# A change to a kernel

A Trainium2 kernel in Tile for eight cores. Each change is traced through the code before it is run; then its result is given, and at the end why.

## The inputs

From the reference program:

~~~python
kernel_name = 'mk_adaln_ffn_d1_seqx_r8_5de5d0'
~~~

The reference program's inputs, by name, type and shape, before any split over the cores:

~~~text
x: bfloat16 [32, 32, 256]
cond_2048: bfloat16 [32, 256]
L0_cond_ada_w: bfloat16 [256, 1536]
L0_cond_ada_b: bfloat16 [1536]
L0_cond_qkv_w: bfloat16 [256, 6144]
L0_cond_qkv_b: bfloat16 [6144]
L0_cond_out_w: bfloat16 [2048, 256]
L0_cond_out_b: bfloat16 [256]
L0_cond_ffn_w1: bfloat16 [256, 1024]
L0_cond_ffn_b1: bfloat16 [1024]
L0_cond_ffn_w2: bfloat16 [1024, 256]
L0_cond_ffn_b2: bfloat16 [256]
L0_ffn_w1: bfloat16 [1024, 256]
L0_ffn_g1: bfloat16 [256]
L0_ffn_w2: bfloat16 [1024, 256]
L0_ffn_g2: bfloat16 [256]
L0_ffn_w3: bfloat16 [256, 1024]
L0_ffn_g3: bfloat16 [1024]
~~~

## The kernel

This version passes the check below.

~~~python
from concourse import mybir
import concourse.bass as bass
BF = mybir.dt.bfloat16
F16 = mybir.dt.float16
F32 = mybir.dt.float32
ALU = mybir.AluOpType
ACT = mybir.ActivationFunctionType
AX = mybir.AxisListType
ENG = mybir.EngineType
CORES = ("core_a", "core_b", "hbm")
ATANH_HALF = 0.5493061443340549
MAGIC = 1536.0
GROUPS = [list(range(8))]
LN_TABLES = "natural_log_exp_and_others"
def input_shard_spec():
    return {
        "x": (CORES, None, None),
        "cond_2048": (CORES, None),
        "L0_ffn_w1": (CORES, None),
        "L0_ffn_w2": (CORES, None),
        "L0_ffn_w3": (None, CORES),
    }
def kernel(tc, ins, outs):
    nc = tc.nc
    with (
        tc.sbuf_pool(name="sb", bufs=1) as sb,
        tc.psum_pool(name="ps", bufs=1) as ps,
        tc.manual_schedule(engines={ENG.PE, ENG.DVE, ENG.Activation, ENG.Pool, ENG.SP}),
    ):
        body(tc, nc, ins, outs[0], sb, ps)
def body(tc, nc, ins, out, sb, ps):
    P = 128
    DH_SCALE = 128 ** -0.5
    V, A, G, T, SP = nc.vector, nc.scalar, nc.gpsimd, nc.tensor, nc.sync
    def flat(ap):
        return ap.rearrange("p a b -> p (a b)")
    def mm(n=512, dt=F32, name="mm"):
        return ps.tile([P, n], dt, name=name, tag="mm", bufs=6)
    cond = sb.tile([P, 256], BF, name="cond")
    SP.dma_start(out=cond[:], in_=ins["cond_2048"][:, :].unsqueeze(1).to_broadcast([4, 32, 256]))
    x_t = sb.tile([P, 256], BF, name="x_t")
    ada_w = sb.tile([P, 2, 1536], BF, name="ada_w")
    ada_src = ins["L0_cond_ada_w"].rearrange("(k p) n -> p k n", p=P)
    def load_ada(a, b):
        SP.dma_start(out=ada_w[:, :, a:b], in_=ada_src[:, :, a:b])
    load_ada(256, 512)
    load_ada(0, 256)
    qvb = sb.tile([48, P], BF, name="qvb")
    SP.dma_start(out=qvb[:], in_=ins["L0_cond_qkv_b"].rearrange("(r d) -> r d", d=P))
    wqk = [sb.tile([P, 2, 2, 512], BF, name=f"wqk{g}") for g in range(4)]
    wv = [sb.tile([P, 2, 512], BF, name=f"wv{g}") for g in range(4)]
    qkv_src = ins["L0_cond_qkv_w"].rearrange("(k p) (j n) -> p k j n", p=P, j=3)
    wsh = sb.tile([P, 3, 256], BF, name="wsh")
    for g in range(4):
        for j in range(2):
            SP.dma_start(out=wqk[g][:, :, j, :], in_=qkv_src[:, :, j, g * 512:(g + 1) * 512])
    for g in range(4):
        SP.dma_start(out=wv[g][:], in_=qkv_src[:, :, 2, g * 512:(g + 1) * 512])
    wo = [sb.tile([P, 4, 256], BF, name=f"wo{g}") for g in range(4)]
    wo_src = ins["L0_cond_out_w"].rearrange("(h p) n -> p h n", p=P)
    for g in range(4):
        SP.dma_start(out=wo[g][:], in_=wo_src[:, g * 4:(g + 1) * 4, :])
    SP.dma_start(out=wsh[:, 0, :], in_=ins["L0_ffn_w1"][:, :])
    SP.dma_start(out=wsh[:, 1, :], in_=ins["L0_ffn_w2"][:, :])
    SP.dma_start(out=wsh[:, 2, :].rearrange("p (a h) -> p a h", a=2), in_=ins["L0_ffn_w3"].rearrange("(a p) h -> p a h", p=P))
    load_ada(512, 1024)
    load_ada(1024, 1536)
    wf1 = sb.tile([P, 2, 1024], BF, name="wf1")
    wf2 = sb.tile([P, 8, 256], BF, name="wf2")
    gb = sb.tile([P, 2, 256], BF, name="gb")
    g3b = sb.tile([P, 1024], BF, name="g3b")
    SP.dma_start(out=wf1[:], in_=ins["L0_cond_ffn_w1"].rearrange("(k p) n -> p k n", p=P))
    def load_rest():
        SP.dma_start(out=wf2[:], in_=ins["L0_cond_ffn_w2"].rearrange("(k p) n -> p k n", p=P))
        SP.dma_start(out=gb[:, 0, :], in_=ins["L0_ffn_g1"][:].partition_broadcast(P))
        SP.dma_start(out=gb[:, 1, :], in_=ins["L0_ffn_g2"][:].partition_broadcast(P))
        SP.dma_start(out=g3b[:], in_=ins["L0_ffn_g3"][:].partition_broadcast(P))
    A.preload_act_table_set(LN_TABLES)
    rows = sb.tile([1, 1536 + 256 + 1024 + 256], BF, name="rows")
    adab, outb, b1r, b2r = (rows[:, a:b] for a, b in ((0, 1536), (1536, 1792), (1792, 2816), (2816, 3072)))
    G.dma_start(out=x_t[:], in_=ins["x"].rearrange("b t d -> (b t) d"))
    ident = sb.tile([P, P], BF, name="ident")
    V.memset(ident[:], 0.0)
    G.affine_select(out=ident[:], in_=ident[:], pattern=[[-1, P]], compare_op=ALU.not_equal, fill=1.0, base=0, channel_multiplier=1)
    G.dma_start(out=adab, in_=ins["L0_cond_ada_b"][:].unsqueeze(0))
    junk_w = sb.tile([P, 512], BF, name="junk_w")
    V.memset(junk_w[:], 0.0)
    ones_row = sb.tile([1, P], BF, name="ones_row")
    V.memset(ones_row[:], 1.0)
    eps = sb.tile([P, 3], F32, name="eps")
    V.memset(eps[:, 0:1], 1e-6)
    V.memset(eps[:, 1:2], 1e-8)
    V.memset(eps[:, 2:3], 14.054527699)
    mhalf = sb.tile([P, 1], F32, name="mhalf")
    V.memset(mhalf[:], -0.5)
    ones_mat = sb.tile([P, P], F32, name="ones_mat")
    V.memset(ones_mat[:], 1.0)
    G.dma_start(out=outb, in_=ins["L0_cond_out_b"][:].unsqueeze(0))
    b1c = sb.tile([4, 2, P], BF, name="b1c")
    G.dma_start(out=b1c[:], in_=ins["L0_cond_ffn_b1"].rearrange("(c r d) -> r c d", c=2, d=P))
    G.dma_start(out=b2r, in_=ins["L0_cond_ffn_b2"][:].unsqueeze(0))
    ident16 = sb.tile([P, P], F16, name="ident16")
    G.tensor_copy(out=ident16[:], in_=ident[:])
    chunk_sel = sb.tile([4, 512], BF, name="chunk_sel")
    G.memset(chunk_sel[:], 1.0)
    G.affine_select(out=chunk_sel[:], in_=chunk_sel[:], pattern=[[1, 512]], compare_op=ALU.is_ge, fill=0.0, base=0, channel_multiplier=-P)
    G.affine_select(out=chunk_sel[:], in_=chunk_sel[:], pattern=[[-1, 512]], compare_op=ALU.is_ge, fill=0.0, base=P - 1, channel_multiplier=P)
    bd = sb.tile([P, 16, P], BF, name="bd")
    G.memset(bd[:], 0.0)
    junk_ps = ps.tile([P, 512], F32, name="junk_ps", tag="junk", bufs=1)
    def warm(n, cols=128):
        for _ in range(n):
            T.matmul(junk_ps[:, 0:cols], junk_w[:, 0:128], junk_w[:, 0:cols], start=True, stop=True)
    def ln_stats(src, tag):
        st = sb.tile([P, 6], F32, name=f"st{tag}")
        mv = sb.tile([P, 2], F32, name=f"mv{tag}")
        V.bn_stats(out=st[:], in_=src)
        V.bn_aggr(out=mv[:], in_=st[:])
        return mv
    def rsqrt(src, which, tag, bias=None):
        l = sb.tile([P, 1], F32, name=f"lnv{tag}")
        A.activation(out=l[:], in_=src, func=ACT.Ln, bias=eps[:, which:which + 1])
        r = sb.tile([P, 1], F32, name=f"rstd{tag}")
        if bias is None:
            A.activation(out=r[:], in_=l[:], func=ACT.Exp, scale=-0.5)
        else:
            A.activation(out=r[:], in_=l[:], func=ACT.Exp, scale=-0.5, bias=bias)
        return r
    def transposed(m, tag):
        tp = mm(256, BF, name=f"modps{tag}")
        for k in range(2):
            T.transpose(tp[:, k * P:(k + 1) * P], m[:, k * P:(k + 1) * P], ident[:])
        mT = sb.tile([P, 2, P], BF, name=f"modT{tag}")
        V.tensor_copy(out=flat(mT[:]), in_=tp[:])
        return mT
    warm(4, 512)
    cps = mm(256, BF, name="cps")
    for k in range(2):
        T.transpose(cps[:, k * P:(k + 1) * P], cond[:, k * P:(k + 1) * P], ident[:])
    condT = sb.tile([P, 2, P], BF, name="condT")
    A.copy(out=flat(condT[:]), in_=cps[:])
    mv1 = ln_stats(x_t[:], "1")
    rstd1 = rsqrt(mv1[:, 1:2], 0, "1")
    xn = sb.tile([P, 256], BF, name="xn")
    V.tensor_scalar(out=xn[:], in0=x_t[:], scalar1=mv1[:, 0:1], scalar2=rstd1[:], op0=ALU.subtract, op1=ALU.mult)
    warm(1, 512)
    def ada_bias(a, b):
        pa = mm(b - a, name=f"adaps{a}")
        T.matmul(pa[:], ones_row[:], adab[:, a:b], start=True, stop=False)
        return pa
    def ada_main(pa, a, b):
        for k in range(2):
            T.matmul(pa[:], condT[:, k, :], ada_w[:, k, a:b], start=False, stop=(k == 1))
    def ada_part(a, b):
        pa = ada_bias(a, b)
        ada_main(pa, a, b)
        return pa
    scale1 = ada_bias(256, 512)
    shift1 = ada_bias(0, 256)
    ada_main(scale1, 256, 512)
    ada_main(shift1, 0, 256)
    modt = sb.tile([P, 256], F32, name="modt1")
    V.scalar_tensor_tensor(out=modt[:], in0=scale1[:], scalar=1.0, in1=xn[:], op0=ALU.add, op1=ALU.mult)
    mod = sb.tile([P, 256], BF, name="mod1")
    V.tensor_tensor(out=mod[:], in0=modt[:], in1=shift1[:], op=ALU.add)
    warm(2)
    bps = mm(48, BF, name="bps")
    T.transpose(bps[:], qvb[:], ident[0:48, 0:48])
    qvbT = sb.tile([P, 48], F32, name="qvbT")
    A.copy(out=qvbT[:], in_=bps[:])
    warm(4)
    x1T = transposed(mod, "1")
    warm(3)
    asum = sb.tile([P, 3], F32, name="asum")
    asq = sb.tile([P, 256], BF, name="asq")
    asum_all = sb.tile([P, 8, 3], F32, name="asum_all")
    q_sb = sb.tile([P, 16, P], BF, name="q_sb")
    k_sb = sb.tile([P, 16, P], BF, name="k_sb")
    v_sb = sb.tile([P, 16, P], BF, name="v_sb")
    aT = sb.tile([P, 16, P], BF, name="aT")
    S = {}
    e_in = sb.tile([P, 16, 32], F32, name="e_in")
    e_out = sb.tile([P, 16, 32], BF, name="e_out")
    p_sb = sb.tile([P, 16, 32], BF, name="p_sb")
    pT = sb.tile([P, 16, 32], BF, name="pT")
    smax = sb.tile([P, 16], F32, name="smax")
    ssum = sb.tile([P, 16], F32, name="ssum")
    rsum = sb.tile([P, 16], F32, name="rsum")
    def proj_qk(g):
        hs = slice(g * 4, (g + 1) * 4)
        for j, dst in enumerate((q_sb, k_sb)):
            pp = mm(name=f"qk{g}{j}")
            for h in range(4):
                for k in range(2):
                    T.matmul(pp[:, h * P:(h + 1) * P], wqk[g][:, k, j, h * P:(h + 1) * P], x1T[:, k, :], start=(k == 0), stop=(k == 1))
            if j == 0:
                V.tensor_tensor(
                    out=dst[:, hs, :], in0=pp[:].rearrange("p (h t) -> p h t", h=4),
                    in1=qvbT[:, hs].unsqueeze(2).to_broadcast([P, 4, P]), op=ALU.add)
            else:
                A.copy(out=flat(dst[:, hs, :]), in_=pp[:])
    def scores(g):
        c = g // 2
        if g % 2 == 0:
            S[c] = mm(256, name=f"S{c}")
        for i in range(4):
            h = g * 4 + i
            for b in range(4):
                r = slice(b * 32, (b + 1) * 32)
                T.matmul(S[c][r, (h % 8) * 32:(h % 8) * 32 + 32], q_sb[:, h, r], k_sb[:, h, r], start=True, stop=True)
    def s_view(c):
        return S[c][:].rearrange("p (h s) -> p h s", h=8)
    def soft_max(c):
        hs = slice(c * 8, c * 8 + 8)
        V.tensor_reduce(out=smax[:, hs], in_=s_view(c), axis=AX.X, op=ALU.max)
    def soft_exp(c):
        hs = slice(c * 8, c * 8 + 8)
        V.tensor_tensor(out=e_in[:, hs, :], in0=s_view(c), in1=smax[:, hs].unsqueeze(2).to_broadcast([P, 8, 32]), op=ALU.subtract)
        A.activation(out=flat(e_out[:, hs, :]), in_=flat(e_in[:, hs, :]), func=ACT.Exp, scale=DH_SCALE)
    def soft_norm(c, eng):
        hs = slice(c * 8, c * 8 + 8)
        V.tensor_reduce(out=ssum[:, hs], in_=e_out[:, hs, :], axis=AX.X, op=ALU.add)
        V.reciprocal(out=rsum[:, hs], in_=ssum[:, hs])
        eng.tensor_tensor(out=p_sb[:, hs, :], in0=e_out[:, hs, :], in1=rsum[:, hs].unsqueeze(2).to_broadcast([P, 8, 32]), op=ALU.mult)
    def soft_t(c, engs):
        hs = slice(c * 8, c * 8 + 8)
        V.transpose(out=flat(pT[:, hs, :]), in_=flat(p_sb[:, hs, :]))
        for b in range(4):
            r = slice(b * 32, (b + 1) * 32)
            engs[b].tensor_copy(out=bd[r, hs, r], in_=pT[r, hs, :])
    def proj_v(g):
        pv = mm(name=f"v{g}")
        for k in range(2):
            T.matmul(pv[:], x1T[:, k, :], wv[g][:, k, :], start=(k == 0), stop=(k == 1))
        A.copy(out=flat(v_sb[:, g * 4:(g + 1) * 4, :]), in_=pv[:])
    def attend(g, on_act):
        po = mm(name=f"o{g}")
        for i in range(4):
            h = g * 4 + i
            T.matmul(po[:, i * P:(i + 1) * P], v_sb[:, h, :], bd[:, h, :], start=True, stop=True)
        n = 4 - on_act
        if n:
            V.tensor_tensor(
                out=aT[:, g * 4:g * 4 + n, :], in0=po[:, 0:n * P].rearrange("p (h t) -> p h t", h=n),
                in1=qvbT[:, 32 + g * 4:32 + g * 4 + n].unsqueeze(2).to_broadcast([P, n, P]), op=ALU.add)
        for i in range(n, 4):
            h = g * 4 + i
            A.activation(out=aT[:, h, :], in_=po[:, i * P:(i + 1) * P], func=ACT.Identity, bias=qvbT[:, 32 + h:33 + h])
    acc = ps.tile([P, 256], F32, name="acc", tag="acc", bufs=1)
    def out_proj(g):
        for h in range(g * 4, g * 4 + 4):
            T.matmul(acc[:], aT[:, h, :], wo[g][:, h % 4, :], start=False, stop=(h == 15))
    proj_qk(0)
    proj_qk(1)
    scores(0)
    proj_qk(2)
    scores(1)
    soft_max(0)
    proj_qk(3)
    soft_exp(0)
    scores(2)
    proj_v(0)
    scores(3)
    soft_norm(0, G)
    soft_max(1)
    soft_exp(1)
    proj_v(1)
    soft_t(0, (V, V, G, G))
    proj_v(2)
    proj_v(3)
    attend(0, 4)
    soft_norm(1, V)
    soft_t(1, (V, V, V, G))
    attend(1, 0)
    T.matmul(acc[:], ones_row[:], outb, start=True, stop=False)
    attend(2, 0)
    attend(3, 2)
    out_proj(0)
    out_proj(1)
    for i in range(3):
        A.activation(out=asq[:], in_=wsh[:, i, :], func=ACT.Abs, accum_out=asum[:, i:i + 1])
    with tc.collective(replica_groups=GROUPS, shared_outs=[asum_all[:]], sems=1) as cc:
        inc = cc.remote_dma_broadcast_einops(asum_all[:], asum[:], remote_sem=cc.sems[0], repeat="R p f -> S p R f")
        cc.wait_inc(cc.sems[0], inc, acquire=[asum_all[:]])
    G.memset(wf2[0:1, 0, 0:2], 0.0)
    load_rest()
    out_proj(2)
    ada = sb.tile([P, 1024], F32, name="ada")
    gate1, shift2, scale2p, gate2 = (ada[:, i * 256:(i + 1) * 256] for i in range(4))
    a1 = ada_part(512, 768)
    A.copy(out=gate1, in_=a1[:])
    out_proj(3)
    a2 = ada_part(768, 1280)
    A.copy(out=shift2, in_=a2[:, 0:256])
    A.activation(out=scale2p, in_=a2[:, 256:512], func=ACT.Copy, bias=1.0)
    a3 = ada_part(1280, 1536)
    xr = sb.tile([P, 256], F32, name="xr")
    V.tensor_tensor(out=xr[:], in0=acc[:], in1=gate1, op=ALU.mult)
    V.tensor_tensor(out=xr[:], in0=xr[:], in1=x_t[:], op=ALU.add)
    mv2 = ln_stats(xr[:], "2")
    rstd2 = rsqrt(mv2[:, 1:2], 0, "2")
    modt2 = sb.tile([P, 256], F32, name="modt2")
    V.scalar_tensor_tensor(out=modt2[:], in0=xr[:], scalar=mv2[:, 0:1], in1=scale2p, op0=ALU.subtract, op1=ALU.mult)
    mod2 = sb.tile([P, 256], BF, name="mod2")
    V.scalar_tensor_tensor(out=mod2[:], in0=modt2[:], scalar=rstd2[:], in1=shift2, op0=ALU.mult, op1=ALU.add)
    hps = [mm(name=f"h{half}") for half in range(2)]
    for half in range(2):
        T.matmul(hps[half][:], b1c[:, half, :], chunk_sel[:], start=True, stop=False)
    asumr = sb.tile([P, 3], F32, name="asumr")
    V.tensor_reduce(out=asumr[:], in_=asum_all[:].rearrange("p r f -> p f r"), axis=AX.X, op=ALU.add)
    warm(2, 512)
    tot = mm(3, name="tot")
    T.matmul(tot[:], ones_mat[:], asumr[:], start=True, stop=True)
    x2T = transposed(mod2, "2")
    warm(1, 512)
    A.preload_act_table_set("gelu_and_others")
    def ffn1(half):
        for i in range(4):
            m = half * 4 + i
            cols = slice(m * P, (m + 1) * P)
            o = hps[half][:, i * P:(i + 1) * P]
            for k in range(2):
                T.matmul(o, wf1[:, k, cols], x2T[:, k, :], start=False, stop=(i == 3 and k == 1))
    ffn1(0)
    ffn1(1)
    thr = sb.tile([P, 6], F32, name="thr")
    V.tensor_scalar(out=thr[:, 0:3], in0=tot[:], scalar1=ATANH_HALF / 262144.0, scalar2=ATANH_HALF * 1e-8, op0=ALU.mult, op1=ALU.add)
    V.tensor_scalar(out=thr[:, 3:6], in0=tot[:], scalar1=-ATANH_HALF / 262144.0, scalar2=-ATANH_HALF * 1e-8, op0=ALU.mult, op1=ALU.add)
    s3 = sb.tile([P, 3], F32, name="s3")
    V.tensor_scalar(out=s3[:], in0=tot[:], scalar1=1.0 / 262144.0, scalar2=None, op0=ALU.mult)
    tern = sb.tile([P, 768], BF, name="tern")
    tg = sb.tile([P, 3, 256], BF, name="tg")
    tl = sb.tile([P, 3, 256], BF, name="tl")
    for i in range(3):
        V.tensor_scalar(out=tl[:, i, :], in0=wsh[:, i, :], scalar1=thr[:, 3 + i:4 + i], scalar2=None, op0=ALU.is_lt)
    for i in range(3):
        V.scalar_tensor_tensor(out=tg[:, i, :], in0=wsh[:, i, :], scalar=thr[:, i:i + 1], in1=tl[:, i, :], op0=ALU.is_gt, op1=ALU.subtract)
    hT = sb.tile([P, 8, P], BF, name="hT")
    for half in range(2):
        A.activation(out=flat(hT[:, half * 4:half * 4 + 4, :]), in_=hps[half][:], func=ACT.Gelu)
    A.preload_act_table_set(LN_TABLES)
    lns = sb.tile([P, 6], F32, name="lns")
    A.activation(out=lns[:, 0:3], in_=s3[:], func=ACT.Ln, bias=1.0, scale=1.0)
    A.activation(out=lns[:, 3:6], in_=s3[:], func=ACT.Ln, bias=1.0, scale=-1.0)
    tps = mm(512, BF, name="tps")
    for i in range(2):
        for k in range(2):
            T.transpose(tps[:, i * 256 + k * P:i * 256 + (k + 1) * P], tg[:, i, k * P:(k + 1) * P], ident[:])
    V.tensor_copy(out=tern[:, 0:512], in_=tps[:])
    tps3 = mm(256, BF, name="tps3")
    for a in range(2):
        T.transpose(tps3[:, a * P:(a + 1) * P], tg[:, 2, a * P:(a + 1) * P], ident[:])
    V.tensor_copy(out=tern[:, 512:768], in_=tps3[:])
    wt = sb.tile([P, 8, 512], BF, name="wt")
    w3t = sb.tile([P, 8, 256], BF, name="w3t")
    with tc.collective(replica_groups=GROUPS, shared_outs=[wt[:], w3t[:]], sems=2) as cc:
        inc = [cc.remote_dma_broadcast_einops(dst[:], src, remote_sem=sem, repeat="R p f -> S p R f")
               for dst, src, sem in ((wt, tern[:, 0:512], cc.sems[0]), (w3t, tern[:, 512:768], cc.sems[1]))]
        cc.wait_inc(cc.sems[0], inc[0], acquire=[wt[:]])
        cc.wait_inc(cc.sems[1], inc[1], acquire=[w3t[:]])
    V.tensor_copy(out=gate2, in_=a3[:])
    kap = sb.tile([P, 3], F32, name="kap")
    G.tensor_tensor(out=kap[:], in0=lns[:, 0:3], in1=lns[:, 3:6], op=ALU.subtract)
    G.tensor_scalar(out=kap[:, 0:2], in0=kap[:, 0:2], scalar1=0.5 / 127.0 / 127e4, scalar2=None, op0=ALU.mult)
    G.tensor_scalar(out=kap[:, 2:3], in0=kap[:, 2:3], scalar1=0.5 / 127.0, scalar2=None, op0=ALU.mult)
    acc2 = ps.tile([P, 256], F32, name="acc2", tag="acc", bufs=1)
    T.matmul(acc2[:], ones_row[:], b2r, start=True, stop=False)
    for m in range(8):
        T.matmul(acc2[:], hT[:, m, :], wf2[:, m, :], start=False, stop=(m == 7))
    x3 = sb.tile([P, 256], F32, name="x3")
    V.tensor_tensor(out=x3[:], in0=acc2[:], in1=gate2, op=ALU.mult)
    V.tensor_tensor(out=x3[:], in0=x3[:], in1=xr[:], op=ALU.add)
    warm(6, 512)
    junk = sb.tile([P, 256], F32, name="junk")
    ss = sb.tile([P, 1], F32, name="ss")
    A.activation(out=junk[:], in_=x3[:], func=ACT.Square, scale=1.0 / 16.0, accum_out=ss[:])
    ex = rsqrt(ss[:], 1, "x", bias=eps[:, 2:3])
    A.preload_act_table_set("silu_and_others")
    xg = sb.tile([P, 2, 256], F32, name="xg")
    M12 = sb.tile([P, 2], F32, name="M12")
    G.tensor_tensor(out=xg[:, 1, :], in0=x3[:], in1=gb[:, 1, :], op=ALU.mult)
    V.tensor_tensor(out=xg[:, 0, :], in0=x3[:], in1=gb[:, 0, :], op=ALU.mult)
    for i in range(2):
        V.tensor_reduce(out=M12[:, i:i + 1], in_=xg[:, i, :], axis=AX.X, op=ALU.max, apply_absolute_value=True)
    rM12 = sb.tile([P, 2], F32, name="rM12")
    V.reciprocal(out=rM12[:], in_=M12[:])
    c12 = sb.tile([P, 2], F32, name="c12")
    V.tensor_scalar(out=c12[:], in0=rM12[:], scalar1=127.0, scalar2=ex[:], op0=ALU.mult, op1=ALU.min)
    qx = sb.tile([P, 2, 256], F16, name="qx")
    qT = sb.tile([P, 4, P], BF, name="qT")
    r12 = sb.tile([P, 2], F32, name="r12")
    qps = [mm(256, F16, name=f"qps{i}") for i in range(2)]
    for i in range(2):
        V.tensor_scalar(out=qx[:, i, :], in0=xg[:, i, :], scalar1=c12[:, i:i + 1], scalar2=MAGIC, op0=ALU.mult, op1=ALU.add)
        for k in range(2):
            T.transpose(qps[i][:, k * P:(k + 1) * P], qx[:, i, k * P:(k + 1) * P], ident16[:])
    A.activation(out=flat(qT[:, 0:2, :]), in_=qps[0][:], func=ACT.Copy, bias=-MAGIC)
    V.tensor_scalar(out=flat(qT[:, 2:4, :]), in0=qps[1][:], scalar1=-MAGIC, scalar2=None, op0=ALU.add)
    V.tensor_scalar(out=r12[:], in0=M12[:], scalar1=ex[:], scalar2=127.0, op0=ALU.mult, op1=ALU.max)
    V.tensor_tensor(out=r12[:], in0=r12[:], in1=kap[:, 0:2], op=ALU.mult)
    gp = {}
    for i in range(2):
        for half in range(2):
            gp[i, half] = mm(name=f"glu{i}{half}")
            for k in range(2):
                T.matmul(gp[i, half][:], qT[:, i * 2 + k, :], wt[:, half * 4:half * 4 + 4, i * 256 + k * P:i * 256 + (k + 1) * P], start=(k == 0), stop=(k == 1))
    warm(14, 512)
    sl = sb.tile([P, 1024], F32, name="sl")
    hh = sb.tile([P, 1024], BF, name="hh")
    hg = sb.tile([P, 1024], BF, name="hg")
    junk2 = sb.tile([P, 1024], BF, name="junk2")
    ss3 = sb.tile([P, 2], F32, name="ss3")
    M3 = sb.tile([P, 2], F32, name="M3")
    er2 = sb.tile([P, 1], F32, name="er2")
    V.tensor_tensor(out=er2[:], in0=r12[:, 1:2], in1=r12[:, 1:2], op=ALU.mult)
    V.reciprocal(out=er2[:], in_=er2[:])
    V.tensor_scalar(out=er2[:], in0=er2[:], scalar1=1e-8, scalar2=None, op0=ALU.mult)
    half_cols = [slice(0, 512), slice(512, 1024)]
    for half, cs in enumerate(half_cols):
        A.activation(out=sl[:, cs], in_=gp[0, half][:], func=ACT.Silu, scale=r12[:, 0:1])
    for half, cs in enumerate(half_cols):
        V.tensor_tensor(out=hh[:, cs], in0=gp[1, half][:], in1=sl[:, cs], op=ALU.mult)
        A.activation(out=junk2[:, cs], in_=hh[:, cs], func=ACT.Square, scale=1.0 / 32.0, accum_out=ss3[:, half:half + 1])
    for half, cs in enumerate(half_cols):
        V.tensor_tensor(out=hg[:, cs], in0=hh[:, cs], in1=g3b[:, cs], op=ALU.mult)
    for half, cs in enumerate(half_cols):
        V.tensor_reduce(out=M3[:, half:half + 1], in_=hg[:, cs], axis=AX.X, op=ALU.max, apply_absolute_value=True)
    st3 = sb.tile([P, 1], F32, name="st3")
    G.tensor_scalar(out=st3[:], in0=ss3[:, 0:1], scalar1=ss3[:, 1:2], scalar2=er2[:], op0=ALU.add, op1=ALU.add)
    e3 = sb.tile([P, 1], F32, name="e3")
    G.tensor_tensor(out=e3[:], in0=st3[:], in1=mhalf[:], op=ALU.pow)
    m3 = sb.tile([P, 1], F32, name="m3")
    V.tensor_scalar(out=m3[:], in0=M3[:, 0:1], scalar1=M3[:, 1:2], scalar2=1e4, op0=ALU.max, op1=ALU.mult)
    rm3 = sb.tile([P, 1], F32, name="rm3")
    V.reciprocal(out=rm3[:], in_=m3[:])
    c3 = sb.tile([P, 1], F32, name="c3")
    V.tensor_scalar(out=c3[:], in0=rm3[:], scalar1=e3[:], scalar2=127e4, op0=ALU.min, op1=ALU.mult)
    q3 = sb.tile([P, 1024], F16, name="q3")
    q3T = sb.tile([P, 8, P], BF, name="q3T")
    tps3 = []
    for half, cs in enumerate(half_cols):
        V.tensor_scalar(out=q3[:, cs], in0=hg[:, cs], scalar1=c3[:], scalar2=MAGIC, op0=ALU.mult, op1=ALU.add)
        tps3.append([mm(256, F16, name=f"q3ps{half}{j}") for j in range(2)])
        for i in range(4):
            m = half * 4 + i
            T.transpose(tps3[half][i // 2][:, (i % 2) * P:(i % 2 + 1) * P], q3[:, m * P:(m + 1) * P], ident16[:])
    for half in range(2):
        V.tensor_scalar(out=flat(q3T[:, half * 4:half * 4 + 2, :]), in0=tps3[half][0][:], scalar1=-MAGIC, scalar2=None, op0=ALU.add)
        A.activation(out=flat(q3T[:, half * 4 + 2:half * 4 + 4, :]), in_=tps3[half][1][:], func=ACT.Copy, bias=-MAGIC)
    r3 = sb.tile([P, 1], F32, name="r3")
    V.tensor_scalar(out=r3[:], in0=m3[:], scalar1=e3[:], scalar2=1.0, op0=ALU.mult, op1=ALU.max)
    V.tensor_scalar(out=r3[:], in0=r3[:], scalar1=kap[:, 2:3], scalar2=1e-4, op0=ALU.mult, op1=ALU.mult)
    acc3 = ps.tile([P, 256], F32, name="acc3", tag="acc", bufs=1)
    for m in range(8):
        T.matmul(acc3[:], q3T[:, m, :], w3t[:, m, :], start=(m == 0), stop=(m == 7))
    y = sb.tile([P, 256], BF, name="y")
    V.scalar_tensor_tensor(out=y[:], in0=acc3[:], scalar=r3[:], in1=x_t[:], op0=ALU.mult, op1=ALU.add)
    yall = sb.tile([P, 8, 256], BF, name="yall")
    with tc.collective(replica_groups=GROUPS, shared_outs=[yall[:]], sems=1) as cc:
        inc = cc.remote_dma_broadcast_einops(yall[:], y[:], remote_sem=cc.sems[0], repeat="R p f -> S p R f")
        cc.wait_inc(cc.sems[0], inc, acquire=[yall[:]])
    SP.dma_start(out=out.rearrange("(r a) b f -> (a b) r f", r=8), in_=yall[:])
~~~

## The check

Each version is built for the chip and then run in the instruction-level simulator with its race detector on. The run must end, and the outputs must be finite and agree with the reference within bounds. A version can fail by a data race, a semaphore race, a deadlock, NaN or inf, wrong values, a read of memory that it has not written, or a refusal by the build. The simulator fills memory that was never written with NaN and refuses most reads of bytes that still belong to an earlier tile. Tile gives a tile its slot at its first write; tiles of one tag take their slots in the order in which the code first writes them, while other ready work may be reordered; a deadlock over slots is found when the kernel is built. The race detector takes semaphore waits and drains, with what follows from them, as order. Queue order serves between TensorE's matmuls and transposes, except in the row-tile case below; on another engine it does not order a compute instruction's write after an earlier compute instruction's read, whatever the distance. It also counts as data races, when nothing orders them, two engines on one PSUM bank and 32-partition quadrant, reads included; two matmuls from different row tiles of one tiling mode into one bank and quadrant; and two Pool instructions in which different Q7 cores both read or both write the same 16 partitions, the cores being counted from each operand's start partition. A wait on an engine's compute instruction covers its earlier compute instructions. Most reads of SBUF or PSUM bytes last written under another tensor's name are refused, padding included.

## Change 1, to the kernel above

~~~diff
--- before.py
+++ after.py
@@ -45,8 +45,8 @@
         SP.dma_start(out=ada_w[:, :, a:b], in_=ada_src[:, :, a:b])
     load_ada(256, 512)
     load_ada(0, 256)
-    qvb = sb.tile([48, P], BF, name="qvb")
-    SP.dma_start(out=qvb[:], in_=ins["L0_cond_qkv_b"].rearrange("(r d) -> r d", d=P))
+    qb = sb.tile([16, P], BF, name="qb")
+    SP.dma_start(out=qb[:], in_=ins["L0_cond_qkv_b"][0:2048].rearrange("(r d) -> r d", d=P))
     wqk = [sb.tile([P, 2, 2, 512], BF, name=f"wqk{g}") for g in range(4)]
     wv = [sb.tile([P, 2, 512], BF, name=f"wv{g}") for g in range(4)]
     qkv_src = ins["L0_cond_qkv_w"].rearrange("(k p) (j n) -> p k j n", p=P, j=3)
@@ -59,12 +59,13 @@
     wo = [sb.tile([P, 4, 256], BF, name=f"wo{g}") for g in range(4)]
     wo_src = ins["L0_cond_out_w"].rearrange("(h p) n -> p h n", p=P)
     for g in range(4):
+        if g == 3:
+            load_ada(512, 768)
         SP.dma_start(out=wo[g][:], in_=wo_src[:, g * 4:(g + 1) * 4, :])
     SP.dma_start(out=wsh[:, 0, :], in_=ins["L0_ffn_w1"][:, :])
     SP.dma_start(out=wsh[:, 1, :], in_=ins["L0_ffn_w2"][:, :])
     SP.dma_start(out=wsh[:, 2, :].rearrange("p (a h) -> p a h", a=2), in_=ins["L0_ffn_w3"].rearrange("(a p) h -> p a h", p=P))
-    load_ada(512, 1024)
-    load_ada(1024, 1536)
+    load_ada(768, 1536)
     wf1 = sb.tile([P, 2, 1024], BF, name="wf1")
     wf2 = sb.tile([P, 8, 256], BF, name="wf2")
     gb = sb.tile([P, 2, 256], BF, name="gb")
@@ -76,8 +77,8 @@
         SP.dma_start(out=gb[:, 1, :], in_=ins["L0_ffn_g2"][:].partition_broadcast(P))
         SP.dma_start(out=g3b[:], in_=ins["L0_ffn_g3"][:].partition_broadcast(P))
     A.preload_act_table_set(LN_TABLES)
-    rows = sb.tile([1, 1536 + 256 + 1024 + 256], BF, name="rows")
-    adab, outb, b1r, b2r = (rows[:, a:b] for a, b in ((0, 1536), (1536, 1792), (1792, 2816), (2816, 3072)))
+    rows = sb.tile([1, 1536 + 256 + 256 + 2048], BF, name="rows")
+    adab, outb, b2r, vbr = (rows[:, a:b] for a, b in ((0, 1536), (1536, 1792), (1792, 2048), (2048, 4096)))
     G.dma_start(out=x_t[:], in_=ins["x"].rearrange("b t d -> (b t) d"))
     ident = sb.tile([P, P], BF, name="ident")
     V.memset(ident[:], 0.0)
@@ -95,6 +96,7 @@
     V.memset(mhalf[:], -0.5)
     ones_mat = sb.tile([P, P], F32, name="ones_mat")
     V.memset(ones_mat[:], 1.0)
+    G.dma_start(out=vbr, in_=ins["L0_cond_qkv_b"][4096:6144].unsqueeze(0))
     G.dma_start(out=outb, in_=ins["L0_cond_out_b"][:].unsqueeze(0))
     b1c = sb.tile([4, 2, P], BF, name="b1c")
     G.dma_start(out=b1c[:], in_=ins["L0_cond_ffn_b1"].rearrange("(c r d) -> r c d", c=2, d=P))
@@ -105,8 +107,8 @@
     G.memset(chunk_sel[:], 1.0)
     G.affine_select(out=chunk_sel[:], in_=chunk_sel[:], pattern=[[1, 512]], compare_op=ALU.is_ge, fill=0.0, base=0, channel_multiplier=-P)
     G.affine_select(out=chunk_sel[:], in_=chunk_sel[:], pattern=[[-1, 512]], compare_op=ALU.is_ge, fill=0.0, base=P - 1, channel_multiplier=P)
-    bd = sb.tile([P, 16, P], BF, name="bd")
-    G.memset(bd[:], 0.0)
+    neg_ident = sb.tile([P, P], BF, name="neg_ident")
+    G.tensor_scalar(out=neg_ident[:], in0=ident[:], scalar1=-1.0, scalar2=None, op0=ALU.mult)
     junk_ps = ps.tile([P, 512], F32, name="junk_ps", tag="junk", bufs=1)
     def warm(n, cols=128):
         for _ in range(n):
@@ -164,10 +166,10 @@
     mod = sb.tile([P, 256], BF, name="mod1")
     V.tensor_tensor(out=mod[:], in0=modt[:], in1=shift1[:], op=ALU.add)
     warm(2)
-    bps = mm(48, BF, name="bps")
-    T.transpose(bps[:], qvb[:], ident[0:48, 0:48])
-    qvbT = sb.tile([P, 48], F32, name="qvbT")
-    A.copy(out=qvbT[:], in_=bps[:])
+    bps = mm(16, BF, name="bps")
+    T.transpose(bps[:], qb[:], ident[0:16, 0:16])
+    qbT = sb.tile([P, 16], F32, name="qbT")
+    A.copy(out=qbT[:], in_=bps[:])
     warm(4)
     x1T = transposed(mod, "1")
     warm(3)
@@ -196,7 +198,7 @@
             if j == 0:
                 V.tensor_tensor(
                     out=dst[:, hs, :], in0=pp[:].rearrange("p (h t) -> p h t", h=4),
-                    in1=qvbT[:, hs].unsqueeze(2).to_broadcast([P, 4, P]), op=ALU.add)
+                    in1=qbT[:, hs].unsqueeze(2).to_broadcast([P, 4, P]), op=ALU.add)
             else:
                 A.copy(out=flat(dst[:, hs, :]), in_=pp[:])
     def scores(g):
@@ -213,39 +215,45 @@
     def soft_max(c):
         hs = slice(c * 8, c * 8 + 8)
         V.tensor_reduce(out=smax[:, hs], in_=s_view(c), axis=AX.X, op=ALU.max)
-    def soft_exp(c):
+    def exp_act(c):
+        hs = slice(c * 8, c * 8 + 8)
+        A.activation(out=flat(e_out[:, hs, :]), in_=flat(e_in[:, hs, :]), func=ACT.Exp, scale=DH_SCALE)
+    def soft_exp(c, defer=False):
         hs = slice(c * 8, c * 8 + 8)
         V.tensor_tensor(out=e_in[:, hs, :], in0=s_view(c), in1=smax[:, hs].unsqueeze(2).to_broadcast([P, 8, 32]), op=ALU.subtract)
-        A.activation(out=flat(e_out[:, hs, :]), in_=flat(e_in[:, hs, :]), func=ACT.Exp, scale=DH_SCALE)
+        if not defer:
+            exp_act(c)
+    def soft_sum(c):
+        hs = slice(c * 8, c * 8 + 8)
+        V.tensor_reduce(out=ssum[:, hs], in_=e_out[:, hs, :], axis=AX.X, op=ALU.add)
+    def soft_rcp(c):
+        hs = slice(c * 8, c * 8 + 8)
+        V.reciprocal(out=rsum[:, hs], in_=ssum[:, hs])
     def soft_norm(c, eng):
         hs = slice(c * 8, c * 8 + 8)
-        V.tensor_reduce(out=ssum[:, hs], in_=e_out[:, hs, :], axis=AX.X, op=ALU.add)
-        V.reciprocal(out=rsum[:, hs], in_=ssum[:, hs])
         eng.tensor_tensor(out=p_sb[:, hs, :], in0=e_out[:, hs, :], in1=rsum[:, hs].unsqueeze(2).to_broadcast([P, 8, 32]), op=ALU.mult)
-    def soft_t(c, engs):
+    def soft_t(c):
         hs = slice(c * 8, c * 8 + 8)
         V.transpose(out=flat(pT[:, hs, :]), in_=flat(p_sb[:, hs, :]))
-        for b in range(4):
-            r = slice(b * 32, (b + 1) * 32)
-            engs[b].tensor_copy(out=bd[r, hs, r], in_=pT[r, hs, :])
     def proj_v(g):
         pv = mm(name=f"v{g}")
+        T.matmul(pv[:], ones_row[:], vbr[:, g * 512:(g + 1) * 512], start=True, stop=False)
         for k in range(2):
-            T.matmul(pv[:], x1T[:, k, :], wv[g][:, k, :], start=(k == 0), stop=(k == 1))
+            T.matmul(pv[:], x1T[:, k, :], wv[g][:, k, :], start=False, stop=(k == 1))
         A.copy(out=flat(v_sb[:, g * 4:(g + 1) * 4, :]), in_=pv[:])
     def attend(g, on_act):
         po = mm(name=f"o{g}")
         for i in range(4):
             h = g * 4 + i
-            T.matmul(po[:, i * P:(i + 1) * P], v_sb[:, h, :], bd[:, h, :], start=True, stop=True)
-        n = 4 - on_act
+            for b in range(4):
+                r = slice(b * 32, (b + 1) * 32)
+                T.matmul(po[:, i * P + b * 32:i * P + b * 32 + 32], v_sb[r, h, :], pT[r, h, :], start=True, stop=True)
+        n = (4 - on_act) * P
+        dst = flat(aT[:, g * 4:(g + 1) * 4, :])
         if n:
-            V.tensor_tensor(
-                out=aT[:, g * 4:g * 4 + n, :], in0=po[:, 0:n * P].rearrange("p (h t) -> p h t", h=n),
-                in1=qvbT[:, 32 + g * 4:32 + g * 4 + n].unsqueeze(2).to_broadcast([P, n, P]), op=ALU.add)
-        for i in range(n, 4):
-            h = g * 4 + i
-            A.activation(out=aT[:, h, :], in_=po[:, i * P:(i + 1) * P], func=ACT.Identity, bias=qvbT[:, 32 + h:33 + h])
+            V.tensor_copy(out=dst[:, 0:n], in_=po[:, 0:n])
+        if n < 512:
+            A.copy(out=dst[:, n:], in_=po[:, n:])
     acc = ps.tile([P, 256], F32, name="acc", tag="acc", bufs=1)
     def out_proj(g):
         for h in range(g * 4, g * 4 + 4):
@@ -261,22 +269,31 @@
     scores(2)
     proj_v(0)
     scores(3)
+    soft_sum(0)
+    soft_max(1)
+    soft_rcp(0)
+    soft_exp(1, defer=True)
     soft_norm(0, G)
-    soft_max(1)
-    soft_exp(1)
     proj_v(1)
-    soft_t(0, (V, V, G, G))
+    exp_act(1)
     proj_v(2)
+    soft_sum(1)
+    soft_t(0)
+    soft_rcp(1)
+    soft_norm(1, V)
     proj_v(3)
+    soft_t(1)
     attend(0, 4)
-    soft_norm(1, V)
-    soft_t(1, (V, V, V, G))
     attend(1, 0)
     T.matmul(acc[:], ones_row[:], outb, start=True, stop=False)
-    attend(2, 0)
+    ada = sb.tile([P, 1024], F32, name="ada")
+    gate1, shift2, scale2p, gate2 = (ada[:, i * 256:(i + 1) * 256] for i in range(4))
+    a1 = ada_part(512, 768)
+    out_proj(0)
+    attend(2, 4)
     attend(3, 2)
-    out_proj(0)
     out_proj(1)
+    A.copy(out=gate1, in_=a1[:])
     for i in range(3):
         A.activation(out=asq[:], in_=wsh[:, i, :], func=ACT.Abs, accum_out=asum[:, i:i + 1])
     with tc.collective(replica_groups=GROUPS, shared_outs=[asum_all[:]], sems=1) as cc:
@@ -285,10 +302,6 @@
     G.memset(wf2[0:1, 0, 0:2], 0.0)
     load_rest()
     out_proj(2)
-    ada = sb.tile([P, 1024], F32, name="ada")
-    gate1, shift2, scale2p, gate2 = (ada[:, i * 256:(i + 1) * 256] for i in range(4))
-    a1 = ada_part(512, 768)
-    A.copy(out=gate1, in_=a1[:])
     out_proj(3)
     a2 = ada_part(768, 1280)
     A.copy(out=shift2, in_=a2[:, 0:256])
@@ -309,10 +322,10 @@
     asumr = sb.tile([P, 3], F32, name="asumr")
     V.tensor_reduce(out=asumr[:], in_=asum_all[:].rearrange("p r f -> p f r"), axis=AX.X, op=ALU.add)
     warm(2, 512)
+    x2T = transposed(mod2, "2")
     tot = mm(3, name="tot")
     T.matmul(tot[:], ones_mat[:], asumr[:], start=True, stop=True)
-    x2T = transposed(mod2, "2")
-    warm(1, 512)
+    warm(2)
     A.preload_act_table_set("gelu_and_others")
     def ffn1(half):
         for i in range(4):
@@ -331,10 +344,14 @@
     tern = sb.tile([P, 768], BF, name="tern")
     tg = sb.tile([P, 3, 256], BF, name="tg")
     tl = sb.tile([P, 3, 256], BF, name="tl")
-    for i in range(3):
+    def compare(i):
+        V.tensor_scalar(out=tg[:, i, :], in0=wsh[:, i, :], scalar1=thr[:, i:i + 1], scalar2=None, op0=ALU.is_gt)
         V.tensor_scalar(out=tl[:, i, :], in0=wsh[:, i, :], scalar1=thr[:, 3 + i:4 + i], scalar2=None, op0=ALU.is_lt)
-    for i in range(3):
-        V.scalar_tensor_tensor(out=tg[:, i, :], in0=wsh[:, i, :], scalar=thr[:, i:i + 1], in1=tl[:, i, :], op0=ALU.is_gt, op1=ALU.subtract)
+    def tern_t(dst, i):
+        for k in range(2):
+            o = dst[:, k * P:(k + 1) * P]
+            T.matmul(o, tg[:, i, k * P:(k + 1) * P], ident[:], start=True, stop=False)
+            T.matmul(o, tl[:, i, k * P:(k + 1) * P], neg_ident[:], start=False, stop=True)
     hT = sb.tile([P, 8, P], BF, name="hT")
     for half in range(2):
         A.activation(out=flat(hT[:, half * 4:half * 4 + 4, :]), in_=hps[half][:], func=ACT.Gelu)
@@ -342,15 +359,23 @@
     lns = sb.tile([P, 6], F32, name="lns")
     A.activation(out=lns[:, 0:3], in_=s3[:], func=ACT.Ln, bias=1.0, scale=1.0)
     A.activation(out=lns[:, 3:6], in_=s3[:], func=ACT.Ln, bias=1.0, scale=-1.0)
-    tps = mm(512, BF, name="tps")
-    for i in range(2):
-        for k in range(2):
-            T.transpose(tps[:, i * 256 + k * P:i * 256 + (k + 1) * P], tg[:, i, k * P:(k + 1) * P], ident[:])
+    acc2 = ps.tile([P, 256], F32, name="acc2", tag="acc", bufs=1)
+    T.matmul(acc2[:], ones_row[:], b2r, start=True, stop=False)
+    def ffn2(half):
+        for m in range(half * 4, half * 4 + 4):
+            T.matmul(acc2[:], hT[:, m, :], wf2[:, m, :], start=False, stop=(m == 7))
+    for i in range(3):
+        compare(i)
+    tps = mm(512, name="tps")
+    tern_t(tps[:, 0:256], 0)
+    ffn2(0)
+    tern_t(tps[:, 256:512], 1)
+    ffn2(1)
+    tps2 = mm(256, name="tps2")
+    tern_t(tps2[:], 2)
     V.tensor_copy(out=tern[:, 0:512], in_=tps[:])
-    tps3 = mm(256, BF, name="tps3")
-    for a in range(2):
-        T.transpose(tps3[:, a * P:(a + 1) * P], tg[:, 2, a * P:(a + 1) * P], ident[:])
-    V.tensor_copy(out=tern[:, 512:768], in_=tps3[:])
+    V.tensor_copy(out=gate2, in_=a3[:])
+    V.tensor_copy(out=tern[:, 512:768], in_=tps2[:])
     wt = sb.tile([P, 8, 512], BF, name="wt")
     w3t = sb.tile([P, 8, 256], BF, name="w3t")
     with tc.collective(replica_groups=GROUPS, shared_outs=[wt[:], w3t[:]], sems=2) as cc:
@@ -358,19 +383,13 @@
                for dst, src, sem in ((wt, tern[:, 0:512], cc.sems[0]), (w3t, tern[:, 512:768], cc.sems[1]))]
         cc.wait_inc(cc.sems[0], inc[0], acquire=[wt[:]])
         cc.wait_inc(cc.sems[1], inc[1], acquire=[w3t[:]])
-    V.tensor_copy(out=gate2, in_=a3[:])
     kap = sb.tile([P, 3], F32, name="kap")
     G.tensor_tensor(out=kap[:], in0=lns[:, 0:3], in1=lns[:, 3:6], op=ALU.subtract)
-    G.tensor_scalar(out=kap[:, 0:2], in0=kap[:, 0:2], scalar1=0.5 / 127.0 / 127e4, scalar2=None, op0=ALU.mult)
-    G.tensor_scalar(out=kap[:, 2:3], in0=kap[:, 2:3], scalar1=0.5 / 127.0, scalar2=None, op0=ALU.mult)
-    acc2 = ps.tile([P, 256], F32, name="acc2", tag="acc", bufs=1)
-    T.matmul(acc2[:], ones_row[:], b2r, start=True, stop=False)
-    for m in range(8):
-        T.matmul(acc2[:], hT[:, m, :], wf2[:, m, :], start=False, stop=(m == 7))
+    G.tensor_scalar(out=kap[:], in0=kap[:], scalar1=0.5 / 127.0 / 127e4, scalar2=None, op0=ALU.mult)
     x3 = sb.tile([P, 256], F32, name="x3")
     V.tensor_tensor(out=x3[:], in0=acc2[:], in1=gate2, op=ALU.mult)
     V.tensor_tensor(out=x3[:], in0=x3[:], in1=xr[:], op=ALU.add)
-    warm(6, 512)
+    warm(9, 512)
     junk = sb.tile([P, 256], F32, name="junk")
     ss = sb.tile([P, 1], F32, name="ss")
     A.activation(out=junk[:], in_=x3[:], func=ACT.Square, scale=1.0 / 16.0, accum_out=ss[:])
@@ -399,8 +418,8 @@
     V.tensor_scalar(out=r12[:], in0=M12[:], scalar1=ex[:], scalar2=127.0, op0=ALU.mult, op1=ALU.max)
     V.tensor_tensor(out=r12[:], in0=r12[:], in1=kap[:, 0:2], op=ALU.mult)
     gp = {}
-    for i in range(2):
-        for half in range(2):
+    for half in range(2):
+        for i in range(2):
             gp[i, half] = mm(name=f"glu{i}{half}")
             for k in range(2):
                 T.matmul(gp[i, half][:], qT[:, i * 2 + k, :], wt[:, half * 4:half * 4 + 4, i * 256 + k * P:i * 256 + (k + 1) * P], start=(k == 0), stop=(k == 1))
@@ -410,31 +429,27 @@
     hg = sb.tile([P, 1024], BF, name="hg")
     junk2 = sb.tile([P, 1024], BF, name="junk2")
     ss3 = sb.tile([P, 2], F32, name="ss3")
-    M3 = sb.tile([P, 2], F32, name="M3")
+    M3 = sb.tile([P, 1], F32, name="M3")
     er2 = sb.tile([P, 1], F32, name="er2")
     V.tensor_tensor(out=er2[:], in0=r12[:, 1:2], in1=r12[:, 1:2], op=ALU.mult)
     V.reciprocal(out=er2[:], in_=er2[:])
-    V.tensor_scalar(out=er2[:], in0=er2[:], scalar1=1e-8, scalar2=None, op0=ALU.mult)
+    V.tensor_scalar(out=er2[:], in0=er2[:], scalar1=1e-8 / 127e4 ** 2, scalar2=None, op0=ALU.mult)
     half_cols = [slice(0, 512), slice(512, 1024)]
     for half, cs in enumerate(half_cols):
         A.activation(out=sl[:, cs], in_=gp[0, half][:], func=ACT.Silu, scale=r12[:, 0:1])
     for half, cs in enumerate(half_cols):
         V.tensor_tensor(out=hh[:, cs], in0=gp[1, half][:], in1=sl[:, cs], op=ALU.mult)
-        A.activation(out=junk2[:, cs], in_=hh[:, cs], func=ACT.Square, scale=1.0 / 32.0, accum_out=ss3[:, half:half + 1])
-    for half, cs in enumerate(half_cols):
+        A.activation(out=junk2[:, cs], in_=hh[:, cs], func=ACT.Square, scale=1.0 / 32.0 / 127e4, accum_out=ss3[:, half:half + 1])
         V.tensor_tensor(out=hg[:, cs], in0=hh[:, cs], in1=g3b[:, cs], op=ALU.mult)
-    for half, cs in enumerate(half_cols):
-        V.tensor_reduce(out=M3[:, half:half + 1], in_=hg[:, cs], axis=AX.X, op=ALU.max, apply_absolute_value=True)
+    V.tensor_reduce(out=M3[:], in_=hg[:], axis=AX.X, op=ALU.max, apply_absolute_value=True)
     st3 = sb.tile([P, 1], F32, name="st3")
     G.tensor_scalar(out=st3[:], in0=ss3[:, 0:1], scalar1=ss3[:, 1:2], scalar2=er2[:], op0=ALU.add, op1=ALU.add)
     e3 = sb.tile([P, 1], F32, name="e3")
     G.tensor_tensor(out=e3[:], in0=st3[:], in1=mhalf[:], op=ALU.pow)
-    m3 = sb.tile([P, 1], F32, name="m3")
-    V.tensor_scalar(out=m3[:], in0=M3[:, 0:1], scalar1=M3[:, 1:2], scalar2=1e4, op0=ALU.max, op1=ALU.mult)
     rm3 = sb.tile([P, 1], F32, name="rm3")
-    V.reciprocal(out=rm3[:], in_=m3[:])
+    V.reciprocal(out=rm3[:], in_=M3[:])
     c3 = sb.tile([P, 1], F32, name="c3")
-    V.tensor_scalar(out=c3[:], in0=rm3[:], scalar1=e3[:], scalar2=127e4, op0=ALU.min, op1=ALU.mult)
+    V.tensor_scalar(out=c3[:], in0=rm3[:], scalar1=127.0, scalar2=e3[:], op0=ALU.mult, op1=ALU.min)
     q3 = sb.tile([P, 1024], F16, name="q3")
     q3T = sb.tile([P, 8, P], BF, name="q3T")
     tps3 = []
@@ -448,8 +463,8 @@
         V.tensor_scalar(out=flat(q3T[:, half * 4:half * 4 + 2, :]), in0=tps3[half][0][:], scalar1=-MAGIC, scalar2=None, op0=ALU.add)
         A.activation(out=flat(q3T[:, half * 4 + 2:half * 4 + 4, :]), in_=tps3[half][1][:], func=ACT.Copy, bias=-MAGIC)
     r3 = sb.tile([P, 1], F32, name="r3")
-    V.tensor_scalar(out=r3[:], in0=m3[:], scalar1=e3[:], scalar2=1.0, op0=ALU.mult, op1=ALU.max)
-    V.tensor_scalar(out=r3[:], in0=r3[:], scalar1=kap[:, 2:3], scalar2=1e-4, op0=ALU.mult, op1=ALU.mult)
+    V.tensor_scalar(out=r3[:], in0=M3[:], scalar1=e3[:], scalar2=127.0, op0=ALU.mult, op1=ALU.max)
+    V.tensor_tensor(out=r3[:], in0=r3[:], in1=kap[:, 2:3], op=ALU.mult)
     acc3 = ps.tile([P, 256], F32, name="acc3", tag="acc", bufs=1)
     for m in range(8):
         T.matmul(acc3[:], q3T[:, m, :], w3t[:, m, :], start=(m == 0), stop=(m == 7))
~~~

### Trace

1. The diff, in order.
- `qvb` [48,128] becomes `qb` [16,128], the Q biases only. The `ada_w` loads split at 768, with 512:768 moved before `wo[3]`.
- `rows` grows to 4096 columns. `b1r` goes and `vbr` comes, with a Pool DMA.
- `bd` goes; `neg_ident` comes on Pool.
- `bps`/`qbT` shrink to 16 columns.
- Softmax splits into `exp_act`, `soft_sum`, `soft_rcp`, `soft_norm` and `soft_t`, reordered.
- `proj_v` adds the bias by a K=1 matmul. `attend` uses 32-partition slices of `v_sb` and `pT`, and plain copies evacuate it.
- `a1` and `out_proj(0)` move earlier. `tot` and `x2T` swap.
- The ternary transposes become matmul pairs into fp32 `tps`/`tps2`. `acc2` and `gate2` move up.
- - The scale factors in `kap`, `e3`, `c3`, `r3` are moved, `M3` becomes one column, and the `gp` loops swap.

2. Loads. Does each read have a writer? `a1` reads `ada_w[:, :, 512:768]`, written by `load_ada(512, 768)`. `a2` (768:1280) and `a3` (1280:1536) come from `load_ada(768, 1536)`. `qb` takes 0:2048, which is 16×128. `vbr` takes 4096:6144, the V third. The row ranges 0:1536, 1536:1792, 1792:2048 and 2048:4096 are disjoint and fill 4096. `b1r` had no reader. All bytes have writers.

3. `neg_ident` is written on Pool from `ident`, which Pool's `affine_select` wrote. Both start at partition 0, so each Q7 core handles its own 16 partitions. It is SBUF only, so Pool may touch it.

4. Softmax order. V runs sum 0, max 1, rcp 0, subtract 1; Pool multiplies `p_sb` 0; then V does sum 1, transpose 0, rcp 1, norm 1, transpose 1. `soft_sum(1)` needs `exp_act(1)`, which stands before it on the Scalar queue and needs only `e_in` 1. Each producer is written before its reader, and no cycle appears. The 32×32 block transpose gives `pT[s, h, t]` within partition block b, as the new matmul expects.

5. `proj_v`: K=1, M=128, N=512, `start=True`, then two K=128 matmuls with `start=False`. The first clears the bank's bits and writes bias to every partition, and the others add. Attention rows sum to one, so adding the V bias before attention gives the same value up to rounding.

6. `attend(0, 4)`, first head, by hand. `po` is one [128,512] fp32 tile, 2048 bytes, exactly one bank. The line is `T.matmul(po[:, i * P + b * 32:i * P + b * 32 + 32], v_sb[r, h, :], pT[r, h, :], start=True, stop=True)`.
- b=0: stationary `v_sb[0:32, 0, :]` is [32,128], moving `pT[0:32, 0, :]` is [32,32], output partitions 0:128, columns 0:32.
- b=1: operands start at partition 32, output partitions 0:128, columns 32:64.
- b=2 and b=3: operands start at partitions 64 and 96, columns 64:96 and 96:128.
- Middle, i=2, b=1: operand partitions 32:64, columns 288:320. Last, i=3, b=3: operand partitions 96:128, columns 480:512.

Values: column t of block b sums only over its own s, so the arithmetic equals the block-diagonal product. Each `start=True` clears bits across the bank, but no group continues after its own single matmul, so no data is lost that way.

7. Question: what orders b=0 against b=1? The row of the array follows the operands' SBUF start partition, so the four matmuls sit in row tiles 0, 32, 64 and 96. All are 32 rows by 128 columns, one tiling mode. Each output covers all four quadrants of the same bank. The Trainium skill, on the PSUM page, says that different row tiles cannot access one bank at the same time and that software must synchronise them; two such writes into one bank and quadrant raise a collision at four or more fp32 columns per matmul. Here there are 32. Disjoint columns do not help, since the rule is by bank and quadrant. The tensor engine page says matmuls of different row groups run concurrently, starting about 4 ns apart.

8. Could anything order them? They are consecutive on T, with no wait, drain or other instruction between. Queue order between TensorE instructions is excepted across row tiles by the check, and all four write the same tile `po`, so no slot wait falls between them. The earlier `scores` differ: `S[c][r, ...]` with K=128 uses column tiles into disjoint quadrants. The suspicion stands: the first two matmuls of `attend(0, 4)` conflict.

9. Could the build stop first over slots? The `mm` tag has 6 bufs. `o0, o1, a1, o2, o3`: `a1` is released by `A.copy(out=gate1, ...)`, which follows only the `attend(3, 2)` copies. Six slots hold these five, and the preceding `v` tiles are freed by Scalar copies already queued. Later, `a3` is held until `V.tensor_copy(out=gate2, in_=a3[:])`, which precedes the `tps2` copy on V and needs nothing of `tps2`; the PE write of `tps2` can therefore wait even for `a3`. `acc2` waits for the read of `acc` in `xr`, long before it on V. No cycle.

10. Operand legality. `tern_t` writes fp32 PSUM from bf16 operands, `start=True` then `start=False` on the same columns, with each pair finished before the next clears the bank. `ffn2` between pairs writes another bank. The results are (w>t) minus (w<−t), as before. PSUM reads by `tensor_copy` and `A.copy` are allowed. Nothing here is refused.

11. Rescaling. `e3` now carries 127e4. `c3` is min(127/M, 127e4·e), as before. `r3` is max(M·127e4·e, 127)·0.5/127/127e4, which equals max(M·e, 1e-4)·0.5/127. The swapped `gp` loops need two `qps` and four `gp` slots, six in all. Values agree.

12. Weighing. The build should succeed and the arithmetic is sound. The fault met first, on every schedule, is the row-tile conflict in `attend`: four matmuls from different row tiles into one bank and the same quadrants, unordered. The forecast is a data race reported by the detector.

Verdict before the run: it fails with a data race (chance of passing: 4 in 100).

### Result

The version failed with a data race.

~~~text
concourse.bass_interp.WorkerRaceCondition: Worker process crashed during simulation: 1 (exit code 1), 2 (exit code 1), 3 (exit code 1), 4 (exit code 1), 5 (exit code 1), 6 (exit code 1), 7 (exit code 1), 8 (exit code 1)
Worker 1 raised bass_rust.PsumBankConflict: PSUM bank conflict (core 0): PE WRITE(o0_429) and the earlier PE WRITE(o0_429) both use PSUM bank 2, partitions 0-31, and nothing orders them: the earlier instruction is PE instruction #332 and engine PE is only synchronized with PE instructions through #318. PSUM collision: two Tensor Engine matmuls from different row tiles (stationary operands at SBUF partitions 0 and 32, tiling mode 32x128) write the same PSUM bank quadrant (partitions 0-127 and 0-127) without ordering. The PE array runs different row tiles of one tiling mode concurrently; on trn2 [cut]
Prior Instruction I-430 :  PE Matmult wait:S[DVE_88]>=26 out=[dt.float32@o0_429_set:[[512, 128], [1, 32]]] in=[dt.bfloat16@pT_244_set:[[512, 32], [1, 32]], dt.bfloat16@v_sb_239_set:[[2048, 32], [1, 128]]] start_tensor_calc=True stop_tensor_calc=True tile_size=(32, 128) tile_position=(0, 0) ldweights=False  layer=timed_kernel
Current Instruction I-431 :  PE Matmult out=[dt.float32@o0_429_set+32:[[512, 128], [1, 32]]] in=[dt.bfloat16@pT_244_set+16384:[[512, 32], [1, 32]], dt.bfloat16@v_sb_239_set+65536:[[2048, 32], [1, 128]]] start_tensor_calc=True stop_tensor_calc=True tile_size=(32, 128) tile_position=(32, 0) ldweights=False  layer=timed_kernel
Prior Instruction Traceback:
File "kernel.py", line 30, in kernel
body(tc, nc, ins, outs[0], sb, ps)
File "kernel.py", line 286, in body
attend(0, 4)
File "kernel.py", line 250, in attend
T.matmul(po[:, i * P + b * 32:i * P + b * 32 + 32], v_sb[r, h, :], pT[r, h, :], start=True, stop=True)
Current 
~~~

## Trying a fix

Step 7 found this fault. The message's `o0_429` in bank 2 is `po` of `attend(0, 4)`; I-430 (PE instruction #332, b=0, tile position (32-row tile) 0) and I-431 (b=1, row tile 32) have no order between them, PE being synchronised only through #318.

~~~diff
--- before.py
+++ after.py
@@ -243,16 +243,16 @@
         A.copy(out=flat(v_sb[:, g * 4:(g + 1) * 4, :]), in_=pv[:])
     def attend(g, on_act):
-        po = mm(name=f"o{g}")
-        for i in range(4):
-            h = g * 4 + i
-            for b in range(4):
-                r = slice(b * 32, (b + 1) * 32)
-                T.matmul(po[:, i * P + b * 32:i * P + b * 32 + 32], v_sb[r, h, :], pT[r, h, :], start=True, stop=True)
-        n = (4 - on_act) * P
-        dst = flat(aT[:, g * 4:(g + 1) * 4, :])
-        if n:
-            V.tensor_copy(out=dst[:, 0:n], in_=po[:, 0:n])
-        if n < 512:
-            A.copy(out=dst[:, n:], in_=po[:, n:])
+        for b in range(4):
+            r = slice(b * 32, (b + 1) * 32)
+            po = mm(P, name=f"o{g}{b}")
+            for i in range(4):
+                h = g * 4 + i
+                T.matmul(po[:, i * 32:(i + 1) * 32], v_sb[r, h, :], pT[r, h, :], start=True, stop=True)
+            dst = aT[:, g * 4:(g + 1) * 4, r]
+            src = po[:].rearrange("p (h t) -> p h t", h=4)
+            if b < 4 - on_act:
+                V.tensor_copy(out=dst, in_=src)
+            else:
+                A.copy(out=dst, in_=src)
     acc = ps.tile([P, 256], F32, name="acc", tag="acc", bufs=1)
     def out_proj(g):
~~~

Each row tile now has its own PSUM tile, so a bank holds matmuls of one row tile until a copy has read it; reuse waits for that copy, which waited for the matmuls. Four tiles per group plus `a1` need five of six slots, and no copy depends on a later tile. The 3-D strided copies into `aT` interleave 32-column runs from two engines in `attend(3, 2)`, at disjoint bytes. A second fault hidden by the first remains possible; a pass is likely. Chance of passing: 86 in 100.

The patched version passed the check.

The run confirms that the patched version builds and agrees with the reference in the simulator; it was not run on a chip. The patch cures the fault: row tiles may still overlap, each in its own bank. It gives up the single `po` tile and the contiguous copies: the four calls of `attend` now make 16 copies where change 1 made five. Four tiles per group out of six slots make a later group wait for earlier copies. Going back to `bd` and the 128-row matmuls would also remove the fault, but would undo that part of the change.

## Why change 1 failed

The row-tile rule decides the case; a skill page (PSUM) and the message both give it. Before the change each head was one 128-row matmul against `bd`, so all writes to `po` came from one row tile and queue order served.

A chip would be harmed too: the PSUM page records measured error 1004 on trn2 for such writes at four or more fp32 columns. This kernel on a chip: not run.

The trace in hindsight. The forecast was right. Step 7 decided it and step 8 closed the escape by finding no wait between the matmuls. The simulated run got as far as `attend`, so the build did not refuse the kernel and found no slot deadlock, which settles the doubts of steps 9 and 10 on that. The rescaled arithmetic of step 11 lies after the failure; the pass of the patched version, which leaves those lines alone, supports it.

To carry over. When matmuls of one tiling mode sit in different row tiles, as after a full-height matmul is split into 32-partition contraction slices, check whether any two of them write the same PSUM bank and quadrant with nothing but queue order between them. Disjoint columns and TensorE queue order do not make that safe; separate banks, or a wait for the earlier matmul, do.
